# A change to a kernel

A Trainium2 kernel in raw Bass. Each change is traced through the code before it is run; then its result is given, and at the end why.

## The kernel

This version passes the check below. Parts that the changes do not touch are left out, as marked.

~~~python
from contextlib import ExitStack
import concourse.bass as bass
import numpy as np
from concourse import mybir
F32 = mybir.dt.float32
BF16 = mybir.dt.bfloat16
FP16 = mybir.dt.float16
I32 = mybir.dt.int32
ALU = mybir.AluOpType
ACT = mybir.ActivationFunctionType
AX_X = mybir.AxisListType.X
P = 128
EPS = 1e-5
def gnn_kernel(nc, x, src, dst, etype, eweight, w0, b0, gamma, beta, w1, wcomp, b1, out, x1_dram):
    N, D = x.shape
    E = src.shape[0]
    K = w1.shape[0]
    R = wcomp.shape[0]
    assert D == P
    TILES = -(-E // P)
    UNIT = 32
    TILES = -(-TILES // UNIT) * UNIT
    HB = -(-N // P)
    NTAIL = N - (HB - 1) * P
    NPAD = HB * P
    WIN = 12
    LAST_BASE = NPAD - WIN
    PASSES = -(-N // WIN) + 1
    KEYS = HB * WIN
    BATCH = 16
    NB = TILES // BATCH
    BW = BATCH * WIN
    TG = -(-TILES // P)
    TLAST = TILES - (TG - 1) * P
    FULL_ROWS = E // P - (TG - 1) * P
    REST = E % P
    HALF = 8
    RING = 2 * HALF
    GROUPS = P // R
    GT = TILES // GROUPS
    CT = 13
    CHUNKS = GT // CT
    assert GT % CT == 0 and CT * GROUPS * K <= 512 and TLAST == 32 and 0 < REST
    with ExitStack() as ctx:
        def sb(name, shape, dt):
            return ctx.enter_context(nc.sbuf_tensor(name, shape, dt))
        def ps(name, shape, dt=F32):
            return ctx.enter_context(nc.psum_tensor(name, shape, dt))
        def sem(name):
            return ctx.enter_context(nc.semaphore(name))
        ident = sb("ident", [P, P], F32)
        ones = sb("ones", [P, P], F32)
        iota_row = sb("iota_row", [P, P], FP16)
        iota_keys = sb("iota_keys", [P, KEYS], FP16)
        iota_blk = sb("iota_blk", [P, HB], F32)
        iota_win = sb("iota_win", [P, WIN], F32)
        win_ends = sb("win_ends", [1, PASSES], F32)
        part_id = sb("part_id", [P, 1], I32)
        rel_id = sb("rel_id", [P, 1], F32)
        X = sb("X", [P, HB, D], F32)
# ... lines 61 to 66 left out
        wblk = sb("wblk", [P, GROUPS, K], F32)
        ew_t = sb("ew_t", [P, TG, P], F32)
        base_t = sb("base_t", [P, TG], F32)
        max_t = sb("max_t", [P, TG], F32)
        rel = sb("rel", [P, TILES], F32)
        relw = sb("relw", [P, TILES], F32)
        ew = sb("ew", [P, TILES], F32)
        src_i = sb("src_i", [P, TILES], I32)
        ohw = sb("ohw", [P, TILES, WIN], BF16)
        zeros = sb("zeros", [P, P], BF16)
        base_row0 = sb("base_row0", [1, TG * P], F32)
        coef = sb("coef", [P, TILES, K], F32)
        base_row = sb("base_row", [1, TG * P], F32)
        span_row = sb("span_row", [1, TG * P], F32)
        base_i = sb("base_i", [1, TG * P], I32)
        span_max = sb("span_max", [1, 1], F32)
        npass_f = sb("npass_f", [1, 1], F32)
        npass_i = sb("npass_i", [1, 1], I32)
        dinv = sb("dinv", [P, HB], F32)
        Xs = sb("Xs", [P, HB, D], F32)
        OHS = 2 * BATCH
        stage0 = sb("stage0", [P, 2, 2, BATCH], F32)
        sums_all = sb("sums", [P, K * NPAD], F32)
        sums = sums_all[:, :].rearrange("p (k n) -> p k n", k=K)
        sum0 = sums_all[:, 0:NPAD]
        def inside(at, dt, *dims, space=sums_all, size=K * NPAD):
            words = -(-int(np.prod(dims)) * (4 if dt in (F32, I32) else 2) // 4)
            assert at + words <= size
            names = "abcd"[:len(dims)]
            view = space[:, at:at + words].bitcast(dt).rearrange(
                f"p ({' '.join(names)}) -> p {' '.join(names)}", **dict(zip(names, dims)))
            return view, at + words
        at = NPAD
        Xp = []
        for _ in range(3):
            part, at = inside(at, BF16, HB, D)
            Xp.append(part)
        counts, at = inside(at, BF16, 2, HB, BW)
        types, at = inside(at, I32, CT * P)
        oh_type, at = inside(at, F32, CT * P)
        dst_ti, at = inside(at, I32, TG, P)
        src_ti, at = inside(at, I32, TG, P)
        dst_t, at = inside(at, F32, TG, P)
        src_t, at = inside(at, F32, TG, P)
        rel_t, at = inside(at, F32, TG, P)
        hist_at = at
        oh_src, at = inside(at, BF16, OHS, P)
        oh_key, at = inside(at, BF16, OHS, KEYS)
        hist_lo, at = inside(hist_at, BF16, 16, P)
        oh_blk, at = inside(at, BF16, TILES, HB)
        idx = sb("idx", [P, 2, HALF], I32)
        ring_words = RING * D + RING * K * WIN
        rings = sb("rings", [P, ring_words], F32)
        G, at = inside(0, F32, RING, D, space=rings, size=ring_words)
        S, at = inside(at, F32, RING, K, WIN, space=rings, size=ring_words)
        keylo, at = inside(0, F32, 2, TILES, space=rings, size=ring_words)
        src_hi, at = inside(at, F32, TILES, space=rings, size=ring_words)
        valid, at = inside(at, F32, TILES, space=rings, size=ring_words)
        int_a, at = inside(at, I32, TILES, space=rings, size=ring_words)
        dst_lo, at = inside(at, F32, TILES, space=rings, size=ring_words)
        dst_hi, at = inside(at, F32, TILES, space=rings, size=ring_words)
        stats = sb("stats", [P, HB, 6], F32)
        mv = sb("mv", [P, HB, 2], F32)
        rstd = sb("rstd", [P, HB], F32)
# ... lines 131 to 133 left out
        Y = sb("Y", [P, HB, D], F32)
        ring_ps = [ps(f"ring_ps{i}", [P, 512]) for i in range(4)]
        z_ps = [ps(f"z_ps{i}", [P, 512]) for i in range(2)]
        misc = [ps(f"misc{i}", [P, 512]) for i in range(2)]
        s_iota = sem("s_iota")
        s_const = sem("s_const")
        s_pad = sem("s_pad")
        s_ldst = sem("s_ldst")
        s_lsrc = sem("s_lsrc")
        s_lew = sem("s_lew")
        s_lx = sem("s_lx")
        s_lw = sem("s_lw")
        s_types = sem("s_types")
        s_dve = sem("s_dve")
        s_tr = sem("s_tr")
        s_tab = sem("s_tab")
        s_prep = sem("s_prep")
        s_hist = sem("s_hist")
        s_histmm = sem("s_histmm")
        s_oht = sem("s_oht")
        s_cmm = sem("s_cmm")
        s_cev = sem("s_cev")
# ... lines 156 to 160 left out
        s_key = sem("s_key")
# ... lines 162 to 164 left out
        s_cnt = sem("s_cnt")
        s_z = sem("s_z")
        s_zadd = sem("s_zadd")
        s_zself = sem("s_zself")
        s_turn = sem("s_turn")
        s_y = sem("s_y")
        s_yev = sem("s_yev")
# ... lines 172 to 182 left out
        s_out = sem("s_out")
        s_ohw = sem("s_ohw")
        s_zero = sem("s_zero")
        def passes(eng):
            eng.wait_ge(s_prep, 1)
            return eng.value_load(npass_i[0:1, 0:1], min_val=1, max_val=PASSES)
        def block_rows(h):
            return P if h < HB - 1 else NTAIL
        def edges_by_tile(a):
            full = (TG - 1) * P * P
            return (a[0:full].rearrange("(g t p) -> t g p", t=P, p=P),
                    a[full:full + FULL_ROWS * P].rearrange("(t p) -> t p", p=P),
                    a[full + FULL_ROWS * P:E].rearrange("(t p) -> t p", t=1))
        block = ctx.enter_context(nc.Block())
        @block.sync
        def _(sp):
            def load_edges(tile, a, signal):
                main, rows, rest = edges_by_tile(a)
                sp.dma_start(tile[:, 0:TG - 1, :], main).then_inc(signal, 16)
                sp.dma_start(tile[0:FULL_ROWS, TG - 1, :], rows).then_inc(signal, 16)
                sp.dma_start(tile[FULL_ROWS:FULL_ROWS + 1, TG - 1, 0:REST], rest).then_inc(signal, 16)
            sp.wait_ge(s_pad, 1)
            load_edges(dst_ti, dst, s_ldst)
            load_edges(src_ti, src, s_lsrc)
            load_edges(ew_t, eweight.rearrange("e o -> (e o)"), s_lew)
            for c in range(CHUNKS):
                if c == 0:
                    sp.wait_ge(s_pad, 2)
                else:
                    sp.wait_ge(s_oht, c)
                for g in range(GROUPS):
                    e0 = (g * GT + c * CT) * P
                    n = min(CT * P, E - e0)
                    sp.dma_start(types[g * R:(g + 1) * R, 0:n],
                                 etype[e0:e0 + n].partition_broadcast(R)).then_inc(s_types, 16)
            sp.wait_ge(s_x1, 1)
            sp.dma_start(x1_dram[0:(HB - 1) * P, :].rearrange("(h p) f -> p h f", p=P),
                         Xs[:, 0:HB - 1, :]).then_inc(s_x1st, 16)
            sp.dma_start(x1_dram[(HB - 1) * P:N, :], Xs[0:NTAIL, HB - 1, :]).then_inc(s_x1st, 16)
            for h in range(HB):
                sp.wait_ge(s_outr, h + 1)
                n = block_rows(h)
                sp.dma_start(out[h * P:h * P + n, :], Y[0:n, h, :]).then_inc(s_out, 16)
            sp.wait_ge(s_out, 16 * HB)
        @block.gpsimd
        def _(pool):
            g = nc.gpsimd
            g.memset(dst_ti[:, TG - 1, :], -1)
            g.memset(src_ti[:, TG - 1, :], 0)
            g.memset(ew_t[:, TG - 1, :], 0.0).then_inc(s_pad, 1)
            g.memset(types[:, :], 0).then_inc(s_pad, 1)
            g.memset(X[:, HB - 1, :], 0.0)
            g.memset(wblk[:, :, :], 0.0).then_inc(s_pad, 1)
            g.memset(ones[:, :], 1.0)
            g.memset(zeros[:, :], 0.0)
            g.memset(ident[:, :], 0.0).then_inc(s_iota, 1)
            pool.wait_ge(s_iota, 1)
            g.affine_select(out=ident[:, :], in_=ident[:, :], compare_op=ALU.not_equal, fill=1.0, base=0,
                            pattern=[[-1, P]], channel_multiplier=1)
            g.memset(eps_c[:, :], EPS)
            imprecise = dict(allow_small_or_imprecise_dtypes=True)
            g.iota(iota_row[:, :], [[1, P]], base=0, channel_multiplier=0, **imprecise)
            g.iota(iota_keys[:, :], [[1, KEYS]], base=1, channel_multiplier=0, **imprecise)
            g.iota(iota_blk[:, :], [[1, HB]], base=0, channel_multiplier=0, **imprecise)
            g.iota(iota_win[:, :], [[1, WIN]], base=0, channel_multiplier=0, **imprecise)
            g.iota(win_ends[:, :], [[WIN, PASSES]], base=WIN, channel_multiplier=0, **imprecise)
            g.iota(part_id[:, :], [[0, 1]], base=0, channel_multiplier=1).then_inc(s_const, 1)
            n_pass = passes(pool)
            with pool.Fori(0, n_pass) as w:
                pool.wait_ge(s_key, w + 1)
                pool.sem_inc(s_turn)
                with pool.Fori(0, NB // 2) as i:
                    for b in range(2):
                        m = w * NB + i * 2 + b
                        pool.wait_ge(s_oh, (m + 1) * BATCH)
                        g.tensor_copy(stage0[:, b, :, :],
                                      keylo[:, :, bass.ds((i * 2 + b) * BATCH, BATCH)]).then_inc(s_stage0, 1)
            pool.wait_ge(s_zself, n_pass * TILES + 1)
            pool.sem_inc(s_turn)
            g.memset(sums_all[:, NPAD:], 0.0)
            pool.wait_ge(s_y, HB)
            g.memset(sum0, 0.0).then_inc(s_zero, 1)
            pool.wait_ge(s_x1st, 32)
            with pool.Fori(0, n_pass) as w:
                with pool.Fori(0, TILES // RING) as i:
                    for b in range(2):
                        pool.wait_ge(s_stage1, w * (TILES // HALF) + i * 2 + b + 1)
                        pool.sem_inc(s_turn)
                        for j in range(HALF):
                            q = b * HALF + j
                            g.indirect_dma_start(G[:, q, :], None, x1_dram[:, :],
                                                 bass.IndirectOffsetOnAxis(ap=idx[:, b, j:j + 1], axis=0)
                                                 ).then_inc(s_g[q], 16)
        @block.scalar
        def _(act):
# ... lines 278 to 285 left out
            act.dma_start(X[0:NTAIL, HB - 1, :], x[(HB - 1) * P:N, :]).then_inc(s_lx, 16)
            for g in range(GROUPS):
                act.dma_start(wblk[g * R:(g + 1) * R, g, :], wcomp).then_inc(s_lw, 16)
            act.wait_ge(s_histmm, TILES + 16)
            a.activation(dinv[:, :], misc[1][:, 0:HB], ACT.Sqrt, bias=ones[:, 0:1]).then_inc(s_deg, 1)
            act.wait_ge(s_xs, 1)
            a.copy(Xp[0][:, :, :], Xs[:, :, :]).then_inc(s_act, 1)
# ... lines 293 to 296 left out
                act.wait_ge(s_xT, q + 1)
                a.copy(sum0[:, 4 * q * P:(4 * q + n) * P], z_ps[q % 2][:, 0:n * P]).then_inc(s_xTc, 1)
            act.sem_inc(s_cnt, 4)
            n_pass = passes(act)
            with act.Fori(0, n_pass) as w:
                with act.Fori(0, NB // 2) as i:
                    for b in range(2):
# ... lines 304 to 331 left out
        def _(pe):
# ... lines 333 to 338 left out
                                    start=True, stop=True)
            last.then_inc(s_tr, 1)
            pe.wait_ge(s_lew, 48)
            for k, by_tile in enumerate((rel_t, src_t, dst_t, ew_t)):
                for g in range(TG):
                    n = P if g < TG - 1 else TLAST
                    last = t.transpose(ring_ps[k][:, g * P:g * P + n], by_tile[0:n, g, :], ident[0:n, 0:n])
                last.then_inc(s_tr, 1)
            pe.wait_ge(s_tab, 2)
            t.matmul(misc[1][:, 0:HB], zeros[:, :], zeros[:, 0:HB], start=True, stop=False,
                     skip_group_check=True)
            pe.sem_inc(s_histmm, 16)
            with pe.Fori(0, TILES // 16) as i:
                for j in range(16):
                    pe.wait_ge(s_hist, i * 16 + (16 + j + 1))
                    t.matmul(misc[1][:, 0:HB], hist_lo[:, j, :], oh_blk[:, bass.ds(i * 16 + j, 1), :],
                             start=False, stop=False, skip_group_check=True).then_inc(s_histmm, 1)
            pe.wait_ge(s_lw, 16 * (6 + GROUPS))
            for c in range(CHUNKS):
                pe.wait_ge(s_oht, c + 1)
                if c >= 1:
                    pe.wait_ge(s_cev, c)
                for j in range(CT):
                    last = t.matmul(misc[0][:, j * GROUPS * K:(j + 1) * GROUPS * K],
                                    oh_type[:, j * P:(j + 1) * P], wblk[:, :, :].rearrange("p g k -> p (g k)"),
                                    start=True, stop=True)
                last.then_inc(s_cmm, 1)
            pe.wait_ge(s_xs, 1)
# ... lines 367 to 376 left out
            def count(m, b, js=range(BATCH)):
                for j in js:
                    pe.wait_ge(s_oh, m * BATCH + (OHS + j + 1))
                    pe.wait_ge(s_cnt, m * BATCH + (j + 1))
                    t.matmul(ring_ps[j % 4][:, 0:KEYS], oh_src[:, b * BATCH + j, :],
                             oh_key[:, b * BATCH + j, :], start=True, stop=True).then_inc(s_cnt_mm, 1)
            def aggregate(m, b):
                pe.wait_ge(s_cnt, m * BATCH + (4 + BATCH))
                pe.wait_ge(s_zadd, m + 1)
                for h in range(HB):
                    for k in range(3):
                        last = t.matmul(z_ps[b][:, 0:BW], Xp[k][:, h, :], counts[:, b, h, :],
                                        start=(h == 0 and k == 0), stop=(h == HB - 1 and k == 2))
                last.then_inc(s_z, 1)
            n_pass = passes(pe)
            pe.wait_ge(s_act, 2)
            pe.wait_ge(s_xs, 3)
            with pe.Fori(0, n_pass) as w:
# ... lines 395 to 402 left out
                count(m + 1, 1)
                aggregate(m, 0)
                aggregate(m + 1, 1)
            pe.wait_ge(s_zself, n_pass * TILES + 1)
            for h in range(HB):
                if h >= 4:
                    pe.wait_ge(s_yev, h - 3)
# ... lines 410 to 440 left out
        @block.vector
        def _(dve):
            v = nc.vector
            chain = [0]
            def done(ins):
                chain[0] += 1
                ins.then_inc(s_dve, 1)
                dve.wait_ge(s_dve, chain[0])
            dve.wait_ge(s_const, 1)
            done(v.tensor_scalar(part_id[:, :], part_id[:, :], R - 1, None, ALU.bitwise_and))
            v.tensor_copy(rel_id[:, :], part_id[:, :])
            dve.wait_ge(s_ldst, 48)
            done(v.tensor_copy(dst_t[:, :, :], dst_ti[:, :, :]))
            done(v.tensor_scalar(rel_t[:, :, :], dst_t[:, :, :], 0.0, 8192.0, ALU.is_lt, ALU.mult))
# ... lines 455 to 470 left out
            done(v.tensor_reduce(npass_f[:, :], win_ends[:, :], AX_X, ALU.add))
            done(v.tensor_scalar(npass_f[:, :], npass_f[:, :], 1.0, None, ALU.add))
            v.tensor_copy(npass_i[:, :], npass_f[:, :]).then_inc(s_prep, 1)
            dve.wait_ge(s_tr, 4)
            cols = slice(0, TILES)
            v.tensor_copy(relw[:, :], ring_ps[0][:, cols])
            v.tensor_copy(rel[:, :], ring_ps[0][:, cols])
            v.tensor_copy(src_i[:, :], ring_ps[1][:, cols])
            done(v.tensor_copy(int_a[:, :], ring_ps[2][:, cols]))
            done(v.tensor_scalar(src_hi[:, :].bitcast(I32), int_a[:, :], 7, 31, ALU.logical_shift_right, ALU.bitwise_and))
            done(v.tensor_copy(dst_hi[:, :], src_hi[:, :].bitcast(I32)))
            done(v.tensor_scalar(int_a[:, :], int_a[:, :], 127, None, ALU.bitwise_and))
            done(v.tensor_copy(dst_lo[:, :], int_a[:, :]))
            done(v.tensor_scalar(int_a[:, :], src_i[:, :], 127, None, ALU.bitwise_and))
            done(v.tensor_copy(keylo[:, 1, :], int_a[:, :]))
            done(v.tensor_scalar(int_a[:, :], src_i[:, :], 7, None, ALU.logical_shift_right))
            done(v.tensor_copy(src_hi[:, :], int_a[:, :]))
            dve.wait_ge(s_tr, 5)
            done(v.tensor_copy(ew[:, :], ring_ps[3][:, cols]))
            done(v.tensor_tensor(oh_blk[:, :, :], iota_blk[:, :].unsqueeze(1).to_broadcast([P, TILES, HB]),
                                 dst_hi[:, :].unsqueeze(2).to_broadcast([P, TILES, HB]), ALU.is_equal)
                 )
            dve.sem_inc(s_tab, 1)
            dve.sem_inc(s_hist, 16)
            with dve.Fori(0, TILES // 16) as i:
                for j in range(16):
                    if j == 0:
                        dve.wait_ge(s_histmm, i * 16 + 16)
                    v.tensor_scalar(hist_lo[:, j, :], iota_row[:, :], dst_lo[:, bass.ds(i * 16 + j, 1)], None,
                                    ALU.is_equal).then_inc(s_hist, 1)
            for c in range(CHUNKS):
                dve.wait_ge(s_types, 16 * GROUPS * (c + 1))
                if c >= 1:
                    dve.wait_ge(s_cmm, c)
                v.tensor_scalar(oh_type[:, :], types[:, :], rel_id[:, :], None, ALU.is_equal).then_inc(s_oht, 1)
                dve.wait_ge(s_cmm, c + 1)
                for g in range(GROUPS):
                    t0 = g * GT + c * CT
                    last = v.tensor_tensor(
                        coef[:, t0:t0 + CT, :],
                        misc[0][:, 0:CT * GROUPS * K].rearrange("p (j g k) -> p j g k", g=GROUPS, k=K)[:, :, g, :],
                        ew[:, t0:t0 + CT].unsqueeze(2).to_broadcast([P, CT, K]), ALU.mult)
                last.then_inc(s_cev, 1)
            dve.wait_ge(s_deg, 1)
            done(v.reciprocal(dinv[:, :], dinv[:, :]))
            dve.wait_ge(s_lx, 32)
# ... lines 517 to 519 left out
            v.tensor_tensor(Y[:, :, :], Xs[:, :, :], Xp[0][:, :, :], ALU.subtract).then_inc(s_xs, 1)
            dve.wait_ge(s_act, 2)
            v.tensor_tensor(Xp[2][:, :, :], Y[:, :, :], Xp[1][:, :, :], ALU.subtract).then_inc(s_xs, 1)
            n_pass = passes(dve)
            def next_windows():
                v.tensor_scalar(relw[:, :], relw[:, :], float(-WIN), None, ALU.add).then_inc(s_ohw, 1)
                v.tensor_scalar(base_row[:, :], base_row[:, :], float(WIN), float(LAST_BASE),
                                ALU.add, ALU.min).then_inc(s_ohw, 1)
            def first_windows():
                done(v.tensor_copy(relw[:, :], rel[:, :]))
                done(v.tensor_copy(base_row[:, :], base_row0[:, :]))
            def one_hots(m, b):
                dve.wait_ge(s_stage0, m + 1)
                dve.wait_ge(s_cnt_mm, (m + 1) * BATCH)
                for j in range(BATCH):
                    q = b * BATCH + j
                    v.tensor_scalar(oh_src[:, q, :], iota_row[:, :], stage0[:, b, 1, j:j + 1], None, ALU.is_equal)
                    v.tensor_scalar(oh_key[:, q, :], iota_keys[:, :], stage0[:, b, 0, j:j + 1], None,
                                    ALU.is_equal).then_inc(s_oh, 1)
            def add_batch(w, i, b):
                m = w * NB + i * 2 + b
                for j in range(BATCH):
                    tile = (i * 2 + b) * BATCH + j
                    at = v.value_load(base_i[0:1, bass.ds(tile, 1)], min_val=0, max_val=LAST_BASE)
                    if j == 0:
                        dve.wait_ge(s_z, m + 3)
                    dve.wait_ge(s_zself, w * TILES + tile + 1)
                    ins = v.tensor_tensor(sum0[:, bass.ds(at, WIN)], sum0[:, bass.ds(at, WIN)],
                                          z_ps[b][:, j * WIN:(j + 1) * WIN], ALU.add)
                    ins.then_inc(s_zself, 1)
                dve.wait_ge(s_zself, w * TILES + (tile + 2))
                dve.sem_inc(s_zadd, 1)
            dve.sem_inc(s_zadd, 2)
            dve.sem_inc(s_zself, 1)
            dve.sem_inc(s_oh, OHS)
            dve.wait_ge(s_xTc, -(-HB // 4))
            with dve.Fori(0, n_pass) as w:
                v.tensor_scalar(valid[:, :], relw[:, :], 0.0, None, ALU.is_ge).then_inc(s_ohw, 1)
                v.scalar_tensor_tensor(keylo[:, 0, :], src_hi[:, :], float(WIN), relw[:, :], ALU.mult,
                                       ALU.add).then_inc(s_ohw, 1)
                dve.wait_ge(s_ohw, w * 6 + 2)
                v.scalar_tensor_tensor(valid[:, :], relw[:, :], float(WIN - 1), valid[:, :], ALU.is_le,
                                       ALU.mult).then_inc(s_ohw, 1)
                dve.wait_ge(s_ohw, w * 6 + 3)
                v.scalar_tensor_tensor(keylo[:, 0, :], keylo[:, 0, :], 1.0, valid[:, :], ALU.add,
                                       ALU.mult).then_inc(s_key, 1)
                one_hots(w * NB, 0)
# ... lines 567 to 572 left out
                add_batch(w, NB // 2 - 1, 0)
                add_batch(w, NB // 2 - 1, 1)
                next_windows()
                dve.wait_ge(s_ohw, w * 6 + 5)
                v.tensor_copy(base_i[:, :], base_row[:, :]).then_inc(s_ohw, 1)
                dve.wait_ge(s_ohw, w * 6 + 6)
                dve.sem_inc(s_turn)
            dve.wait_ge(s_lw, 16 * (6 + GROUPS))
            for h in range(HB):
                dve.wait_ge(s_y, h + 1)
# ... lines 583 to 606 left out
                                       ALU.subtract, ALU.mult)
            last.then_inc(s_x1, 1)
            dve.wait_ge(s_zero, 1)
            first_windows()
            done(v.tensor_copy(base_i[:, :], base_row[:, :]))
            dve.sem_inc(s_add, 4)
            with dve.Fori(0, n_pass) as w:
                v.tensor_tensor(ohw[:, :, :], relw[:, :].unsqueeze(2).to_broadcast([P, TILES, WIN]),
                                iota_win[:, :].unsqueeze(1).to_broadcast([P, TILES, WIN]),
                                ALU.is_equal).then_inc(s_tab, 1)
                dve.wait_ge(s_tab, w + 3)
                dve.sem_inc(s_turn)
                with dve.Fori(0, TILES // RING) as i:
                    for b in range(2):
# ... lines 621 to 626 left out
                            ALU.mult).then_inc(s_S, 1)
                    for j in range(RING):
                        tile = i * RING + j
                        at = v.value_load(base_i[0:1, bass.ds(tile, 1)], min_val=0, max_val=LAST_BASE)
                        dve.wait_ge(s_mm, w * TILES + tile + (RING + 1))
                        dve.wait_ge(s_add, w * TILES + tile + 4)
                        v.tensor_tensor(sums[:, :, bass.ds(at, WIN)], sums[:, :, bass.ds(at, WIN)],
                                        ring_ps[j % 4][:, 0:K * WIN].rearrange("p (k j) -> p k j", j=WIN),
                                        ALU.add).then_inc(s_add, 1)
                dve.wait_ge(s_add, (w + 1) * TILES + 4)
                v.tensor_scalar(relw[:, :], relw[:, :], float(-WIN), None, ALU.add).then_inc(s_key, 1)
                v.tensor_scalar(base_row[:, :], base_row[:, :], float(WIN), float(LAST_BASE),
                                ALU.add, ALU.min).then_inc(s_key, 1)
                dve.wait_ge(s_key, n_pass + w * 3 + 2)
                v.tensor_copy(base_i[:, :], base_row[:, :]).then_inc(s_key, 1)
                dve.wait_ge(s_key, n_pass + w * 3 + 3)
                dve.sem_inc(s_turn)
            for h in range(HB):
                dve.wait_ge(s_y, HB + 2 + h + 1)
                ins = v.tensor_tensor(Y[:, h, :], ring_ps[h % 4][:, 0:D], b1_all[:, :], ALU.add)
# ... lines 647 to 656 left out
_INS = ['x', 'src', 'dst', 'edge_type_32', 'edge_weight1', 'L0_gnn_W', 'L0_gnn_b', 'L0_gnn_gamma',
        'L0_gnn_beta', 'L1_gnn_weight', 'L1_gnn_w_comp', 'L1_gnn_bias_param']
_OUTS = [((3125, 128), 'float32')]
def kernel(**inputs):
# ... lines 661 to 666 left out
    for name in _INS:
        a = _np.ascontiguousarray(inputs[name])
        arrays[f"in_{name}_dram"] = a
        args.append(nc.dram_tensor(f"in_{name}_dram", a.shape, _mybir.dt.from_np(a.dtype), kind="ExternalInput").ap())
    for i, (shape, dtype) in enumerate(_OUTS):
        dt = _mybir.dt.from_np(_np.dtype(dtype))
        args.append(nc.dram_tensor(f"out_{i}_dram", shape, dt, kind="ExternalOutput").ap())
    args.append(nc.dram_tensor("x1_dram", _OUTS[0][0], _mybir.dt.float32, kind="Internal").ap())
# ... lines 675 to 679 left out
~~~

## The check

Each version is built for the chip and then run in the instruction-level simulator with its race detector on. The run must end, and the outputs must be finite and agree with the reference within bounds. A version can fail by a data race, a semaphore race, a deadlock, NaN or inf, wrong values, a read of memory that it has not written, or a refusal by the build. The simulator fills memory that was never written with NaN and refuses most reads of bytes that still belong to an earlier tile.

## Change 1, to the kernel above

~~~diff
--- before.py
+++ after.py
@@ -38,9 +38,11 @@
     RING = 2 * HALF
     GROUPS = P // R
     GT = TILES // GROUPS
-    CT = 13
+    CT = 8
     CHUNKS = GT // CT
-    assert GT % CT == 0 and CT * GROUPS * K <= 512 and TLAST == 32 and 0 < REST
+    CW = CT * GROUPS * K
+    TYPE_SLOTS = 3
+    assert GT % CT == 0 and 2 * CW <= 512 and TLAST == 32 and 0 < REST
     with ExitStack() as ctx:
         def sb(name, shape, dt):
             return ctx.enter_context(nc.sbuf_tensor(name, shape, dt))
@@ -83,7 +85,8 @@
         npass_f = sb("npass_f", [1, 1], F32)
         npass_i = sb("npass_i", [1, 1], I32)
         dinv = sb("dinv", [P, HB], F32)
-        Xs = sb("Xs", [P, HB, D], F32)
+        Xs_all = sb("Xs", [P, HB * D], F32)
+        Xs = Xs_all[:, :].rearrange("p (h f) -> p h f", h=HB)
         OHS = 2 * BATCH
         stage0 = sb("stage0", [P, 2, 2, BATCH], F32)
         sums_all = sb("sums", [P, K * NPAD], F32)
@@ -102,18 +105,21 @@
             part, at = inside(at, BF16, HB, D)
             Xp.append(part)
         counts, at = inside(at, BF16, 2, HB, BW)
-        types, at = inside(at, I32, CT * P)
-        oh_type, at = inside(at, F32, CT * P)
-        dst_ti, at = inside(at, I32, TG, P)
-        src_ti, at = inside(at, I32, TG, P)
-        dst_t, at = inside(at, F32, TG, P)
-        src_t, at = inside(at, F32, TG, P)
-        rel_t, at = inside(at, F32, TG, P)
+        types, at = inside(at, I32, TYPE_SLOTS, CT * P)
+        oh_type, at = inside(at, F32, 2, CT * P)
         hist_at = at
         oh_src, at = inside(at, BF16, OHS, P)
         oh_key, at = inside(at, BF16, OHS, KEYS)
-        hist_lo, at = inside(hist_at, BF16, 16, P)
-        oh_blk, at = inside(at, BF16, TILES, HB)
+        HS = 16
+        ITEMS = TG * WIN
+        hist_lo, at = inside(hist_at, BF16, HS, P)
+        hist_blk, at = inside(at, BF16, ITEMS, HB)
+        is_node, at = inside(at, BF16, 2, WIN, P)
+        dst_ti, at = inside(0, I32, TG, P, space=Xs_all, size=HB * D)
+        src_ti, at = inside(at, I32, TG, P, space=Xs_all, size=HB * D)
+        dst_t, at = inside(at, F32, TG, P, space=Xs_all, size=HB * D)
+        src_t, at = inside(at, F32, TG, P, space=Xs_all, size=HB * D)
+        rel_t, at = inside(at, F32, TG, P, space=Xs_all, size=HB * D)
         idx = sb("idx", [P, 2, HALF], I32)
         ring_words = RING * D + RING * K * WIN
         rings = sb("rings", [P, ring_words], F32)
@@ -123,8 +129,11 @@
         src_hi, at = inside(at, F32, TILES, space=rings, size=ring_words)
         valid, at = inside(at, F32, TILES, space=rings, size=ring_words)
         int_a, at = inside(at, I32, TILES, space=rings, size=ring_words)
-        dst_lo, at = inside(at, F32, TILES, space=rings, size=ring_words)
-        dst_hi, at = inside(at, F32, TILES, space=rings, size=ring_words)
+        node_cnt, at = inside(at, F32, ITEMS, space=rings, size=ring_words)
+        node_i, at = inside(at, I32, ITEMS, space=rings, size=ring_words)
+        node_bits, at = inside(at, I32, ITEMS, space=rings, size=ring_words)
+        node_lo, at = inside(at, F32, ITEMS, space=rings, size=ring_words)
+        node_hi, at = inside(at, F32, ITEMS, space=rings, size=ring_words)
         stats = sb("stats", [P, HB, 6], F32)
         mv = sb("mv", [P, HB, 2], F32)
         rstd = sb("rstd", [P, HB], F32)
@@ -143,8 +152,9 @@
         s_lew = sem("s_lew")
         s_lx = sem("s_lx")
         s_lw = sem("s_lw")
-        s_types = sem("s_types")
+        s_types = [sem(f"s_types{i}") for i in range(TYPE_SLOTS)]
         s_dve = sem("s_dve")
+        s_loop = sem("s_loop")
         s_tr = sem("s_tr")
         s_tab = sem("s_tab")
         s_prep = sem("s_prep")
@@ -165,7 +175,6 @@
         s_cnt = sem("s_cnt")
         s_z = sem("s_z")
         s_zadd = sem("s_zadd")
-        s_zself = sem("s_zself")
         s_turn = sem("s_turn")
         s_y = sem("s_y")
         s_yev = sem("s_yev")
@@ -183,6 +192,7 @@
         s_out = sem("s_out")
         s_ohw = sem("s_ohw")
         s_zero = sem("s_zero")
+        s_relid = sem("s_relid")
         def passes(eng):
             eng.wait_ge(s_prep, 1)
             return eng.value_load(npass_i[0:1, 0:1], min_val=1, max_val=PASSES)
@@ -205,16 +215,15 @@
             load_edges(dst_ti, dst, s_ldst)
             load_edges(src_ti, src, s_lsrc)
             load_edges(ew_t, eweight.rearrange("e o -> (e o)"), s_lew)
+            sp.wait_ge(s_pad, 2)
             for c in range(CHUNKS):
-                if c == 0:
-                    sp.wait_ge(s_pad, 2)
-                else:
-                    sp.wait_ge(s_oht, c)
+                if c >= TYPE_SLOTS:
+                    sp.wait_ge(s_oht, c - TYPE_SLOTS + 1)
                 for g in range(GROUPS):
                     e0 = (g * GT + c * CT) * P
                     n = min(CT * P, E - e0)
-                    sp.dma_start(types[g * R:(g + 1) * R, 0:n],
-                                 etype[e0:e0 + n].partition_broadcast(R)).then_inc(s_types, 16)
+                    sp.dma_start(types[g * R:(g + 1) * R, c % TYPE_SLOTS, 0:n],
+                                 etype[e0:e0 + n].partition_broadcast(R)).then_inc(s_types[c % TYPE_SLOTS], 16)
             sp.wait_ge(s_x1, 1)
             sp.dma_start(x1_dram[0:(HB - 1) * P, :].rearrange("(h p) f -> p h f", p=P),
                          Xs[:, 0:HB - 1, :]).then_inc(s_x1st, 16)
@@ -230,7 +239,7 @@
             g.memset(dst_ti[:, TG - 1, :], -1)
             g.memset(src_ti[:, TG - 1, :], 0)
             g.memset(ew_t[:, TG - 1, :], 0.0).then_inc(s_pad, 1)
-            g.memset(types[:, :], 0).then_inc(s_pad, 1)
+            g.memset(types[:, :, :], 0).then_inc(s_pad, 1)
             g.memset(X[:, HB - 1, :], 0.0)
             g.memset(wblk[:, :, :], 0.0).then_inc(s_pad, 1)
             g.memset(ones[:, :], 1.0)
@@ -247,6 +256,13 @@
             g.iota(iota_win[:, :], [[1, WIN]], base=0, channel_multiplier=0, **imprecise)
             g.iota(win_ends[:, :], [[WIN, PASSES]], base=WIN, channel_multiplier=0, **imprecise)
             g.iota(part_id[:, :], [[0, 1]], base=0, channel_multiplier=1).then_inc(s_const, 1)
+            pool.wait_ge(s_relid, 1)
+            for c in range(CHUNKS):
+                pool.wait_ge(s_types[c % TYPE_SLOTS], 16 * GROUPS * (c // TYPE_SLOTS + 1))
+                if c >= 2:
+                    pool.wait_ge(s_cmm, c - 1)
+                g.tensor_scalar(oh_type[:, c % 2, :], types[:, c % TYPE_SLOTS, :], rel_id[:, :], None,
+                                ALU.is_equal).then_inc(s_oht, 1)
             n_pass = passes(pool)
             with pool.Fori(0, n_pass) as w:
                 pool.wait_ge(s_key, w + 1)
@@ -257,7 +273,7 @@
                         pool.wait_ge(s_oh, (m + 1) * BATCH)
                         g.tensor_copy(stage0[:, b, :, :],
                                       keylo[:, :, bass.ds((i * 2 + b) * BATCH, BATCH)]).then_inc(s_stage0, 1)
-            pool.wait_ge(s_zself, n_pass * TILES + 1)
+            pool.wait_ge(s_zadd, n_pass * NB + 2)
             pool.sem_inc(s_turn)
             g.memset(sums_all[:, NPAD:], 0.0)
             pool.wait_ge(s_y, HB)
@@ -286,7 +302,8 @@
             act.dma_start(X[0:NTAIL, HB - 1, :], x[(HB - 1) * P:N, :]).then_inc(s_lx, 16)
             for g in range(GROUPS):
                 act.dma_start(wblk[g * R:(g + 1) * R, g, :], wcomp).then_inc(s_lw, 16)
-            act.wait_ge(s_histmm, TILES + 16)
+            n_pass = passes(act)
+            act.wait_ge(s_histmm, n_pass * ITEMS + HS)
             a.activation(dinv[:, :], misc[1][:, 0:HB], ACT.Sqrt, bias=ones[:, 0:1]).then_inc(s_deg, 1)
             act.wait_ge(s_xs, 1)
             a.copy(Xp[0][:, :, :], Xs[:, :, :]).then_inc(s_act, 1)
@@ -297,7 +314,6 @@
                 act.wait_ge(s_xT, q + 1)
                 a.copy(sum0[:, 4 * q * P:(4 * q + n) * P], z_ps[q % 2][:, 0:n * P]).then_inc(s_xTc, 1)
             act.sem_inc(s_cnt, 4)
-            n_pass = passes(act)
             with act.Fori(0, n_pass) as w:
                 with act.Fori(0, NB // 2) as i:
                     for b in range(2):
@@ -339,28 +355,29 @@
                                     start=True, stop=True)
             last.then_inc(s_tr, 1)
             pe.wait_ge(s_lew, 48)
-            for k, by_tile in enumerate((rel_t, src_t, dst_t, ew_t)):
+            for k, by_tile in enumerate((rel_t, src_t, ew_t)):
                 for g in range(TG):
                     n = P if g < TG - 1 else TLAST
                     last = t.transpose(ring_ps[k][:, g * P:g * P + n], by_tile[0:n, g, :], ident[0:n, 0:n])
                 last.then_inc(s_tr, 1)
-            pe.wait_ge(s_tab, 2)
+            n_pass = passes(pe)
             t.matmul(misc[1][:, 0:HB], zeros[:, :], zeros[:, 0:HB], start=True, stop=False,
                      skip_group_check=True)
-            pe.sem_inc(s_histmm, 16)
-            with pe.Fori(0, TILES // 16) as i:
-                for j in range(16):
-                    pe.wait_ge(s_hist, i * 16 + (16 + j + 1))
-                    t.matmul(misc[1][:, 0:HB], hist_lo[:, j, :], oh_blk[:, bass.ds(i * 16 + j, 1), :],
+            pe.sem_inc(s_histmm, HS)
+            with pe.Fori(0, n_pass) as w:
+                for q in range(ITEMS):
+                    pe.wait_ge(s_hist, w * ITEMS + (q + 1))
+                    t.matmul(misc[1][:, 0:HB], hist_lo[:, q % HS, :], hist_blk[:, q, :],
                              start=False, stop=False, skip_group_check=True).then_inc(s_histmm, 1)
             pe.wait_ge(s_lw, 16 * (6 + GROUPS))
             for c in range(CHUNKS):
                 pe.wait_ge(s_oht, c + 1)
-                if c >= 1:
-                    pe.wait_ge(s_cev, c)
+                if c >= 2:
+                    pe.wait_ge(s_cev, c - 1)
                 for j in range(CT):
-                    last = t.matmul(misc[0][:, j * GROUPS * K:(j + 1) * GROUPS * K],
-                                    oh_type[:, j * P:(j + 1) * P], wblk[:, :, :].rearrange("p g k -> p (g k)"),
+                    at = (c % 2) * CW + j * GROUPS * K
+                    last = t.matmul(misc[0][:, at:at + GROUPS * K],
+                                    oh_type[:, c % 2, j * P:(j + 1) * P], wblk[:, :, :].rearrange("p g k -> p (g k)"),
                                     start=True, stop=True)
                 last.then_inc(s_cmm, 1)
             pe.wait_ge(s_xs, 1)
@@ -388,7 +405,6 @@
                         last = t.matmul(z_ps[b][:, 0:BW], Xp[k][:, h, :], counts[:, b, h, :],
                                         start=(h == 0 and k == 0), stop=(h == HB - 1 and k == 2))
                 last.then_inc(s_z, 1)
-            n_pass = passes(pe)
             pe.wait_ge(s_act, 2)
             pe.wait_ge(s_xs, 3)
             with pe.Fori(0, n_pass) as w:
@@ -403,7 +419,7 @@
                 count(m + 1, 1)
                 aggregate(m, 0)
                 aggregate(m + 1, 1)
-            pe.wait_ge(s_zself, n_pass * TILES + 1)
+            pe.wait_ge(s_zadd, n_pass * NB + 2)
             for h in range(HB):
                 if h >= 4:
                     pe.wait_ge(s_yev, h - 3)
@@ -441,14 +457,22 @@
         @block.vector
         def _(dve):
             v = nc.vector
-            chain = [0]
-            def done(ins):
-                chain[0] += 1
-                ins.then_inc(s_dve, 1)
-                dve.wait_ge(s_dve, chain[0])
+            class Chain:
+                def __init__(self, signal):
+                    self.signal, self.n = signal, 0
+                def restart(self):
+                    dve.sem_inc(s_turn)
+                    dve.sem_clear(self.signal)
+                    self.n = 0
+                def done(self, ins):
+                    self.n += 1
+                    ins.then_inc(self.signal, 1)
+                    dve.wait_ge(self.signal, self.n)
+            done = Chain(s_dve).done
+            loop = Chain(s_loop)
             dve.wait_ge(s_const, 1)
             done(v.tensor_scalar(part_id[:, :], part_id[:, :], R - 1, None, ALU.bitwise_and))
-            v.tensor_copy(rel_id[:, :], part_id[:, :])
+            v.tensor_copy(rel_id[:, :], part_id[:, :]).then_inc(s_relid, 1)
             dve.wait_ge(s_ldst, 48)
             done(v.tensor_copy(dst_t[:, :, :], dst_ti[:, :, :]))
             done(v.tensor_scalar(rel_t[:, :, :], dst_t[:, :, :], 0.0, 8192.0, ALU.is_lt, ALU.mult))
@@ -471,46 +495,52 @@
             done(v.tensor_reduce(npass_f[:, :], win_ends[:, :], AX_X, ALU.add))
             done(v.tensor_scalar(npass_f[:, :], npass_f[:, :], 1.0, None, ALU.add))
             v.tensor_copy(npass_i[:, :], npass_f[:, :]).then_inc(s_prep, 1)
-            dve.wait_ge(s_tr, 4)
+            n_pass = passes(dve)
+            dve.wait_ge(s_tr, 2)
+            item = [P, TG, WIN]
+            with dve.Fori(0, n_pass) as w:
+                loop.restart()
+                for g in range(TG):
+                    eq = is_node[:, g % 2, :, :]
+                    loop.done(v.tensor_tensor(eq, rel_t[:, g, :].unsqueeze(1).to_broadcast([P, WIN, P]),
+                                              iota_win[:, :].unsqueeze(2).to_broadcast([P, WIN, P]), ALU.is_equal))
+                    last = v.tensor_reduce(node_cnt[:, g * WIN:(g + 1) * WIN], eq, AX_X, ALU.add)
+                loop.done(last)
+                loop.done(v.tensor_tensor(node_i[:, :].rearrange("p (g j) -> p g j", g=TG),
+                                          base_t[:, :].unsqueeze(2).to_broadcast(item),
+                                          iota_win[:, :].unsqueeze(1).to_broadcast(item), ALU.add))
+                loop.done(v.tensor_scalar(node_bits[:, :], node_i[:, :], 127, None, ALU.bitwise_and))
+                loop.done(v.tensor_copy(node_lo[:, :], node_bits[:, :]))
+                loop.done(v.tensor_scalar(node_bits[:, :], node_i[:, :], 7, None, ALU.logical_shift_right))
+                loop.done(v.tensor_copy(node_hi[:, :], node_bits[:, :]))
+                dve.wait_ge(s_histmm, w * ITEMS + HS)
+                loop.done(v.tensor_tensor(hist_blk[:, :, :], node_hi[:, :].unsqueeze(2).to_broadcast([P, ITEMS, HB]),
+                                          iota_blk[:, :].unsqueeze(1).to_broadcast([P, ITEMS, HB]), ALU.is_equal))
+                for q in range(ITEMS):
+                    if q % HS == 0 and q:
+                        dve.wait_ge(s_histmm, w * ITEMS + (q + HS))
+                    v.tensor_scalar(hist_lo[:, q % HS, :], iota_row[:, :], node_lo[:, q:q + 1],
+                                    node_cnt[:, q:q + 1], ALU.is_equal, ALU.mult).then_inc(s_hist, 1)
+                v.tensor_scalar(rel_t[:, :, :], rel_t[:, :, :], float(-WIN), None, ALU.add)
+                loop.done(v.tensor_scalar(base_t[:, :], base_t[:, :], float(WIN), float(LAST_BASE), ALU.add, ALU.min))
+            dve.wait_ge(s_tr, 3)
             cols = slice(0, TILES)
             v.tensor_copy(relw[:, :], ring_ps[0][:, cols])
             v.tensor_copy(rel[:, :], ring_ps[0][:, cols])
-            v.tensor_copy(src_i[:, :], ring_ps[1][:, cols])
-            done(v.tensor_copy(int_a[:, :], ring_ps[2][:, cols]))
-            done(v.tensor_scalar(src_hi[:, :].bitcast(I32), int_a[:, :], 7, 31, ALU.logical_shift_right, ALU.bitwise_and))
-            done(v.tensor_copy(dst_hi[:, :], src_hi[:, :].bitcast(I32)))
-            done(v.tensor_scalar(int_a[:, :], int_a[:, :], 127, None, ALU.bitwise_and))
-            done(v.tensor_copy(dst_lo[:, :], int_a[:, :]))
+            done(v.tensor_copy(src_i[:, :], ring_ps[1][:, cols]))
             done(v.tensor_scalar(int_a[:, :], src_i[:, :], 127, None, ALU.bitwise_and))
             done(v.tensor_copy(keylo[:, 1, :], int_a[:, :]))
             done(v.tensor_scalar(int_a[:, :], src_i[:, :], 7, None, ALU.logical_shift_right))
             done(v.tensor_copy(src_hi[:, :], int_a[:, :]))
-            dve.wait_ge(s_tr, 5)
-            done(v.tensor_copy(ew[:, :], ring_ps[3][:, cols]))
-            done(v.tensor_tensor(oh_blk[:, :, :], iota_blk[:, :].unsqueeze(1).to_broadcast([P, TILES, HB]),
-                                 dst_hi[:, :].unsqueeze(2).to_broadcast([P, TILES, HB]), ALU.is_equal)
-                 )
-            dve.sem_inc(s_tab, 1)
-            dve.sem_inc(s_hist, 16)
-            with dve.Fori(0, TILES // 16) as i:
-                for j in range(16):
-                    if j == 0:
-                        dve.wait_ge(s_histmm, i * 16 + 16)
-                    v.tensor_scalar(hist_lo[:, j, :], iota_row[:, :], dst_lo[:, bass.ds(i * 16 + j, 1)], None,
-                                    ALU.is_equal).then_inc(s_hist, 1)
+            dve.wait_ge(s_tr, 4)
+            done(v.tensor_copy(ew[:, :], ring_ps[2][:, cols]))
             for c in range(CHUNKS):
-                dve.wait_ge(s_types, 16 * GROUPS * (c + 1))
-                if c >= 1:
-                    dve.wait_ge(s_cmm, c)
-                v.tensor_scalar(oh_type[:, :], types[:, :], rel_id[:, :], None, ALU.is_equal).then_inc(s_oht, 1)
                 dve.wait_ge(s_cmm, c + 1)
-                for g in range(GROUPS):
-                    t0 = g * GT + c * CT
-                    last = v.tensor_tensor(
-                        coef[:, t0:t0 + CT, :],
-                        misc[0][:, 0:CT * GROUPS * K].rearrange("p (j g k) -> p j g k", g=GROUPS, k=K)[:, :, g, :],
-                        ew[:, t0:t0 + CT].unsqueeze(2).to_broadcast([P, CT, K]), ALU.mult)
-                last.then_inc(s_cev, 1)
+                part = slice(c * CT, (c + 1) * CT)
+                v.tensor_tensor(coef[:, :, :].rearrange("p (g t) k -> p g t k", g=GROUPS)[:, :, part, :],
+                                misc[0][:, (c % 2) * CW:(c % 2 + 1) * CW].rearrange("p (t g k) -> p g t k", g=GROUPS, k=K),
+                                ew[:, :].rearrange("p (g t) -> p g t", g=GROUPS)[:, :, part].unsqueeze(3)
+                                .to_broadcast([P, GROUPS, CT, K]), ALU.mult).then_inc(s_cev, 1)
             dve.wait_ge(s_deg, 1)
             done(v.reciprocal(dinv[:, :], dinv[:, :]))
             dve.wait_ge(s_lx, 32)
@@ -520,14 +550,15 @@
             v.tensor_tensor(Y[:, :, :], Xs[:, :, :], Xp[0][:, :, :], ALU.subtract).then_inc(s_xs, 1)
             dve.wait_ge(s_act, 2)
             v.tensor_tensor(Xp[2][:, :, :], Y[:, :, :], Xp[1][:, :, :], ALU.subtract).then_inc(s_xs, 1)
-            n_pass = passes(dve)
             def next_windows():
-                v.tensor_scalar(relw[:, :], relw[:, :], float(-WIN), None, ALU.add).then_inc(s_ohw, 1)
-                v.tensor_scalar(base_row[:, :], base_row[:, :], float(WIN), float(LAST_BASE),
-                                ALU.add, ALU.min).then_inc(s_ohw, 1)
-            def first_windows():
-                done(v.tensor_copy(relw[:, :], rel[:, :]))
-                done(v.tensor_copy(base_row[:, :], base_row0[:, :]))
+                v.tensor_scalar(relw[:, :], relw[:, :], float(-WIN), None, ALU.add)
+                loop.done(v.tensor_scalar(base_row[:, :], base_row[:, :], float(WIN), float(LAST_BASE),
+                                          ALU.add, ALU.min))
+                loop.done(v.tensor_copy(base_i[:, :], base_row[:, :]))
+            def starts(tile, n):
+                return nc.values_load_multi_w_load_instructions(
+                    base_i[0:1, bass.ds(tile, n)], engines=[mybir.EngineType.DVE], min_val=0, max_val=LAST_BASE,
+                    skip_runtime_bounds_check_because="clamped to 0..LAST_BASE when made")[1]
             def one_hots(m, b):
                 dve.wait_ge(s_stage0, m + 1)
                 dve.wait_ge(s_cnt_mm, (m + 1) * BATCH)
@@ -538,29 +569,28 @@
                                     ALU.is_equal).then_inc(s_oh, 1)
             def add_batch(w, i, b):
                 m = w * NB + i * 2 + b
+                at = []
+                for j0 in range(0, BATCH, HALF):
+                    at += starts((i * 2 + b) * BATCH + j0, HALF)
+                dve.wait_ge(s_zadd, m + 2)
+                loop.restart()
+                dve.wait_ge(s_z, m + 3)
                 for j in range(BATCH):
-                    tile = (i * 2 + b) * BATCH + j
-                    at = v.value_load(base_i[0:1, bass.ds(tile, 1)], min_val=0, max_val=LAST_BASE)
-                    if j == 0:
-                        dve.wait_ge(s_z, m + 3)
-                    dve.wait_ge(s_zself, w * TILES + tile + 1)
-                    ins = v.tensor_tensor(sum0[:, bass.ds(at, WIN)], sum0[:, bass.ds(at, WIN)],
+                    ins = v.tensor_tensor(sum0[:, bass.ds(at[j], WIN)], sum0[:, bass.ds(at[j], WIN)],
                                           z_ps[b][:, j * WIN:(j + 1) * WIN], ALU.add)
-                    ins.then_inc(s_zself, 1)
-                dve.wait_ge(s_zself, w * TILES + (tile + 2))
-                dve.sem_inc(s_zadd, 1)
+                    if j < BATCH - 1:
+                        loop.done(ins)
+                    else:
+                        ins.then_inc(s_zadd, 1)
             dve.sem_inc(s_zadd, 2)
-            dve.sem_inc(s_zself, 1)
             dve.sem_inc(s_oh, OHS)
             dve.wait_ge(s_xTc, -(-HB // 4))
             with dve.Fori(0, n_pass) as w:
-                v.tensor_scalar(valid[:, :], relw[:, :], 0.0, None, ALU.is_ge).then_inc(s_ohw, 1)
-                v.scalar_tensor_tensor(keylo[:, 0, :], src_hi[:, :], float(WIN), relw[:, :], ALU.mult,
-                                       ALU.add).then_inc(s_ohw, 1)
-                dve.wait_ge(s_ohw, w * 6 + 2)
-                v.scalar_tensor_tensor(valid[:, :], relw[:, :], float(WIN - 1), valid[:, :], ALU.is_le,
-                                       ALU.mult).then_inc(s_ohw, 1)
-                dve.wait_ge(s_ohw, w * 6 + 3)
+                loop.restart()
+                loop.done(v.tensor_scalar(valid[:, :], relw[:, :], 0.0, None, ALU.is_ge))
+                v.scalar_tensor_tensor(keylo[:, 0, :], src_hi[:, :], float(WIN), relw[:, :], ALU.mult, ALU.add)
+                loop.done(v.scalar_tensor_tensor(valid[:, :], relw[:, :], float(WIN - 1), valid[:, :], ALU.is_le,
+                                                 ALU.mult))
                 v.scalar_tensor_tensor(keylo[:, 0, :], keylo[:, 0, :], 1.0, valid[:, :], ALU.add,
                                        ALU.mult).then_inc(s_key, 1)
                 one_hots(w * NB, 0)
@@ -573,10 +603,7 @@
                 add_batch(w, NB // 2 - 1, 0)
                 add_batch(w, NB // 2 - 1, 1)
                 next_windows()
-                dve.wait_ge(s_ohw, w * 6 + 5)
-                v.tensor_copy(base_i[:, :], base_row[:, :]).then_inc(s_ohw, 1)
-                dve.wait_ge(s_ohw, w * 6 + 6)
-                dve.sem_inc(s_turn)
+            dve.wait_ge(s_zadd, n_pass * NB + 2)
             dve.wait_ge(s_lw, 16 * (6 + GROUPS))
             for h in range(HB):
                 dve.wait_ge(s_y, h + 1)
@@ -607,14 +634,15 @@
                                        ALU.subtract, ALU.mult)
             last.then_inc(s_x1, 1)
             dve.wait_ge(s_zero, 1)
-            first_windows()
-            done(v.tensor_copy(base_i[:, :], base_row[:, :]))
+            v.tensor_copy(relw[:, :], rel[:, :])
+            v.tensor_copy(base_row[:, :], base_row0[:, :])
+            done(v.tensor_copy(base_i[:, :], base_row0[:, :]))
             dve.sem_inc(s_add, 4)
             with dve.Fori(0, n_pass) as w:
                 v.tensor_tensor(ohw[:, :, :], relw[:, :].unsqueeze(2).to_broadcast([P, TILES, WIN]),
                                 iota_win[:, :].unsqueeze(1).to_broadcast([P, TILES, WIN]),
-                                ALU.is_equal).then_inc(s_tab, 1)
-                dve.wait_ge(s_tab, w + 3)
+                                ALU.is_equal).then_inc(s_ohw, 1)
+                dve.wait_ge(s_ohw, w + 1)
                 dve.sem_inc(s_turn)
                 with dve.Fori(0, TILES // RING) as i:
                     for b in range(2):
@@ -627,20 +655,17 @@
                             ALU.mult).then_inc(s_S, 1)
                     for j in range(RING):
                         tile = i * RING + j
-                        at = v.value_load(base_i[0:1, bass.ds(tile, 1)], min_val=0, max_val=LAST_BASE)
+                        if j % HALF == 0:
+                            half_starts = starts(tile, HALF)
+                        at = half_starts[j % HALF]
                         dve.wait_ge(s_mm, w * TILES + tile + (RING + 1))
                         dve.wait_ge(s_add, w * TILES + tile + 4)
                         v.tensor_tensor(sums[:, :, bass.ds(at, WIN)], sums[:, :, bass.ds(at, WIN)],
                                         ring_ps[j % 4][:, 0:K * WIN].rearrange("p (k j) -> p k j", j=WIN),
                                         ALU.add).then_inc(s_add, 1)
                 dve.wait_ge(s_add, (w + 1) * TILES + 4)
-                v.tensor_scalar(relw[:, :], relw[:, :], float(-WIN), None, ALU.add).then_inc(s_key, 1)
-                v.tensor_scalar(base_row[:, :], base_row[:, :], float(WIN), float(LAST_BASE),
-                                ALU.add, ALU.min).then_inc(s_key, 1)
-                dve.wait_ge(s_key, n_pass + w * 3 + 2)
-                v.tensor_copy(base_i[:, :], base_row[:, :]).then_inc(s_key, 1)
-                dve.wait_ge(s_key, n_pass + w * 3 + 3)
-                dve.sem_inc(s_turn)
+                loop.restart()
+                next_windows()
             for h in range(HB):
                 dve.wait_ge(s_y, HB + 2 + h + 1)
                 ins = v.tensor_tensor(Y[:, h, :], ring_ps[h % 4][:, 0:D], b1_all[:, :], ALU.add)
~~~

### Trace

1. Diff in order.
- CT 13→8, CW = CT*GROUPS*K, TYPE_SLOTS = 3, new assert.
- Xs becomes a view of Xs_all; dst_ti, src_ti, dst_t, src_t, rel_t move into it.
- types gets 3 slots, oh_type 2; hist_blk, is_node and the node_* buffers are new.
- s_types becomes three semaphores; s_loop and s_relid are new; s_zself goes.
- SP: types ring. Pool: oh_type built there. ACT and PE: `passes` moved up.
- PE: three transposes instead of four, histogram over n_pass*ITEMS, misc[0] used in two halves.
- DVE: Chain with clear, histogram loop, coef product, add_batch on s_loop/s_zadd, `starts` loads, second loop on s_ohw/s_loop.

2. Sizes. R = 32 follows from the kernel name, so GROUPS = 4. N = 3125 gives HB = 25, NPAD = 3200. A transpose bank holds 512 columns, so TG ≤ 4. With TLAST = 32 and GT a multiple of 13, TILES = 416, GT = 104, and CHUNKS goes from 8 to 13. The old last DMA had e0 = 403*128 = 51584, so E exceeds that. The new one has e0 = 408*128 = 52224. E is not printed; 53125 (16 per node plus self edges) fits all constants and gives n = 901. The old sums layout ended at word 25536, so K ≥ 8. With K = 8, 2*CW = 512 meets the assert exactly.

3. Space. In sums: 12800 after counts, 15872 after types, 17920 after oh_type, 19968 and 24768 after oh_src and oh_key; the limit is 25600. is_node ends at 21080. Xs_all holds 5*512 = 2560 of 3200 words. rings uses 2080 + 240 = 2320 of 3584. All fit.

4. Do the moved edge buffers collide with Xs? The write of Xs is partly left out, but it stands after DVE's `dve.wait_ge(s_deg, 1)` and reciprocal. Before that DVE passed s_tr 4, so the rel_t and src_t transposes finished, and its histogram loop has drained. Nothing still reads the old tenants.

5. Types ring. SP at c = 3 waits s_oht 1, at c = 12 waits s_oht 10, so the slot's last reader is finished. Pool waits 64*(c//3+1) on that slot's own semaphore: c = 0 64, c = 3 128, c = 12 320. No two chunks of a slot are in flight together, which meets the Trainium skill's one-semaphore-per-slot warning under its DMA page. Columns 901..1023 of the last chunk hold chunk 9's types; those edges have ew = 0. rel_id is signalled by s_relid. For oh_type, c = 2 waits s_cmm 1 and c = 12 waits s_cmm 11, so chunk c-2 was consumed. Closed.

6. Histogram. ITEMS = 48. The PE seeds s_histmm with 16. DVE for w waits w*48+16 before hist_blk, hence all earlier matmuls are complete. At q = 16 it waits w*48+32 and at q = 32 w*48+48: the reused slots are free. PE waits s_hist w*48+q+1, exactly DVE's count. ACT waits n_pass*48+16. Counts up to 128 are exact in BF16; the reduction writes F32. The rel_t update comes after s_tr 2, the completion of its transpose. Pads sit at -1 minus a base and lose WIN more in each pass, so they stay negative, outside 0..11. Real destinations lie below 3125, so the clamp at 3188 touches only windows without real nodes. The degree totals agree with the old ones.

7. Does the clear race? Every `loop.done` increments and waits on DVE, and `restart` follows the last such wait. In add_batch 15 of 16 adds use s_loop; the last uses s_zadd, and the next batch waits `s_zadd, m + 2` before restart. For m = 0 that is the seed 2; for m = 1 it is 3, the first batch's last add. The value n_pass*NB+2 that Pool and PE wait for is reached once all adds land. In next_windows the counts are 16 and 17 after the final add_batch. In the second loop, s_add is drained before restart. Consistent; the internals of the multi-load helper are not printed.

8. Deadlock? DVE's histogram needs PE only; PE's histogram needs DVE and s_prep. Pool stops at c = 2 until PE finishes its histogram and chunk 0. Then PE c needs cev c-1, DVE c needs cmm c+1, and Pool c needs cmm c-1. No cycle.

9. misc[0] halves. PE writes at `(c % 2) * CW + j * GROUPS * K`, so chunk 0 uses words 0..255, chunk 1 words 256..511. misc[0] is [P, 512] F32: 2048 bytes, one PSUM bank on all partitions. DVE reads `misc[0][:, (c % 2) * CW:(c % 2 + 1) * CW]`. Is anything keeping PE's write of chunk c+1 apart from DVE's read of chunk c?
- c = 0: PE signals s_cmm 1; DVE may read words 0..255.
- PE c = 1: waits only s_oht 2; `if c >= 2` skips the s_cev wait. Pool could make oh_type 1 without any s_cmm. PE writes words 256..511 with no edge to DVE's read.
- c = 2: PE waits s_cev 1, so chunk 0's read is over, but DVE's read of chunk 1 is unordered with it.
- c = 12: PE waits s_cev 11, chunk 10's read; chunk 11's read is unordered.

10. Can another edge close it? PE also waits s_oht c+1; Pool's chunk c waits s_cmm c-1, a PE signal, and SP's DMAs wait s_oht. None depends on DVE's read of c-1. The bytes are disjoint, but the bank is the same. The Trainium skill's PSUM page states that TensorE writes and VectorE accesses in the same bank and quadrant collide, disjoint columns included, and that guarding must go by bank. The old `if c >= 1: pe.wait_ge(s_cev, c)` was that guard; the new one is a chunk too late.

11. Remaining places. The coef product has three free dims and one PSUM input, acceptable to DVE. ew comes from ring_ps[2] after s_tr 4, matching the shortened transposes. ring_ps[0] and [1] are read after s_tr 3 while PE may be writing bank 2 only. Pool's new tensor_scalar touches SBUF only.

12. Weighing. Counters, aliases and space close. The unguarded sharing of misc[0]'s bank, first at chunk 0's read against chunk 1's write, is left. Pool's pace may keep the two apart in time on some schedules, but no semaphore orders them. The forecast is a PSUM bank conflict; the remaining doubt is whether the detector judges by bank or by bytes.

Verdict before the run: it fails with a data race (chance of passing: 33 in 100).

### Result

The version failed with a data race.

~~~text
PsumBankConflict: PSUM bank conflict (core 0): DVE READ(misc0) and the earlier PE WRITE(misc0) both use PSUM bank 6, partitions 0-31, and nothing orders them: the earlier instruction is PE instruction #85 and engine DVE is only synchronized with PE instructions through #77.
Prior Instruction I-959 :  PE Matmult out=[dt.float32@misc0_set+480:[[512, 128], [1, 32]]] in=[dt.float32@wblk_set:[[32, 128], [1, 32]], dt.float32@sums_set+17792:[[25600, 128], [1, 128]]] start_tensor_calc=True stop_tensor_calc=True tile_size=(128, 128) tile_position=(0, 0)  update:S[s_cmm]++1
Current Instruction I-2546 : DVE TensorTensor wait:S[s_cmm]>=1 out=[dt.float32@coef_set:[[3328, 128], [832, 4], [1, 64]]] in=[dt.float32@misc0_set:[[512, 128], [8, 4], [32, 8], [1, 8]], dt.float32@ew_set:[[416, 128], [104, 4], [1, 8], [0, 8]]] op=AluOpType.mult  update:S[s_cev]++1
~~~

## Trying a fix

Steps 9 and 10 found it: PE #85, writing misc0+480, is chunk 1's last matmul, while DVE's I-2546, waiting s_cmm>=1, reads chunk 0 in bank 6 and knows PE only through #77. PE needs s_cev c before every chunk after the first.

~~~diff
--- before.py
+++ after.py
@@ -373,6 +373,6 @@
             for c in range(CHUNKS):
                 pe.wait_ge(s_oht, c + 1)
-                if c >= 2:
-                    pe.wait_ge(s_cev, c - 1)
+                if c >= 1:
+                    pe.wait_ge(s_cev, c)
                 for j in range(CT):
                     at = (c % 2) * CW + j * GROUPS * K
~~~

PE chunk c now starts after DVE's read of chunk c-1, and DVE's read waits for s_cmm c+1, so the two alternate on the bank. No cycle appears: s_cev c needs only s_cmm c, which PE has already signalled. Pool's oh_type buffers and the three type slots keep their counts. The remaining risk is a fault later in the run that this stop hid, such as in the s_loop clears or the left-out lines. Chance of passing: 80 in 100.

The patched version passed the check.

The run confirms that `if c >= 1: pe.wait_ge(s_cev, c)` ends the bank conflict and that nothing hidden behind it fails; the patched version was not run on a chip. This is a cure. It gives up the overlap of PE's chunk c with DVE's read of chunk c-1, so the two halves of `misc[0]` no longer serve it. The forecast's "needs only s_cmm c" is false: DVE's products also stand behind `dve.wait_ge(s_tr, 4)`, signalled by PE before the chunks.

## Why change 1 failed

The Trainium skill's PSUM page gives the rule: a PE write and a DVE access to one bank and quadrant need an order, even at different bytes. Before the change, `if c >= 1: pe.wait_ge(s_cev, c)` and `dve.wait_ge(s_cmm, c + 1)` together ordered every such pair of the chunks on `misc[0]`. The change's `if c >= 2: pe.wait_ge(s_cev, c - 1)` leaves PE's writes of chunk c unordered with DVE's read of chunk c-1, and both halves of `misc[0]` lie in one bank.

On a chip (not run), the PSUM page says an overlap in time raises `PSUM_COLLISION`, and colliding readers mostly get wrong data.

The trace in hindsight. The forecast was right. Steps 9 and 10 decided it.

Step 11 is false: "PE may be writing bank 2 only". DVE reaches those reads after waiting on `s_histmm` counts that PE issues after the ew transposes, so the `ring_ps[2]` writes are over; PE may be writing `misc[1]` or then `misc[0]`. The conclusion that those reads are safe stands.

The message settles step 12's doubt: the detector judges by bank, since the words are disjoint. Its row sizes also confirm K = 8 and TILES = 416. E = 53125 in step 2 was a guess. Step 4's Xs write and step 7's helper rested on unprinted code; the patched version passed with both.

To carry over. When a PSUM buffer is double-buffered and its reuse wait is relaxed by one trip, check that the two halves lie in different banks, or in different 32-partition quadrants of one bank. Disjoint columns of the same bank and quadrant do not let the PE write while DVE reads.
